# A change to a kernel

A Trainium2 kernel in raw Bass. Each change is traced through the code before it is run; then its result is given, and at the end why.

## The inputs

From the reference program:

~~~python
kernel_name = 'mk_seq_postln_d2_jaxref_r8_070d94'
~~~

The reference program's inputs, by name, type and shape:

~~~text
L0_attn_x: float32 [1, 2048, 128]
L0_attn_Wq: float32 [128, 1024]
L0_attn_Wk: float32 [128, 1024]
L0_attn_Wv: float32 [128, 1024]
L0_attn_Wo: float32 [1024, 128]
L0_attn_bo: float32 [128]
L0_ffn_W1: float32 [512, 128]
L0_ffn_b1: float32 [512]
L0_ffn_W2: float32 [128, 512]
L0_ffn_b2: float32 [128]
L1_attn_qkv_w: float32 [192, 128]
L1_attn_qkv_alpha: float32 [192, 1]
L1_attn_bias_q: float32 [1, 16, 1, 1]
L1_attn_bias_k: float32 [1, 16, 1, 1]
L1_attn_q_alpha: float32 [1, 16, 1, 1]
L1_attn_q_zp: float32 [1, 16, 1, 1]
L1_attn_k_alpha: float32 [1, 16, 1, 1]
L1_attn_k_zp: float32 [1, 16, 1, 1]
L1_attn_v_alpha: float32 [1, 16, 1, 1]
L1_attn_v_zp: float32 [1, 16, 1, 1]
L1_attn_attn_alpha: float32 [1, 16, 1, 1]
L1_attn_attn_zp: float32 [1, 16, 1, 1]
L1_attn_proj_w: float32 [128, 64]
L1_attn_proj_b: float32 [128]
L1_attn_proj_alpha: float32 [128, 1]
L1_ffn_Wg: float32 [128, 16]
L1_ffn_bg: float32 [16]
L1_ffn_W1: float32 [16, 128, 512]
L1_ffn_b1: float32 [16, 512]
L1_ffn_W2: float32 [16, 512, 128]
L1_ffn_b2: float32 [16, 128]
~~~

## The kernel

This version passes the check below. Parts that the changes do not touch are left out, as marked.

~~~python
from contextlib import ExitStack
import numpy as np
import concourse.bass as bass
from concourse import mybir
F32 = mybir.dt.float32
F16 = mybir.dt.float16
BF16 = mybir.dt.bfloat16
I32 = mybir.dt.int32
U32 = mybir.dt.uint32
ALU = mybir.AluOpType
ACT = mybir.ActivationFunctionType
AX = mybir.AxisListType.X
P = 128
S = 2048
D = 128
TILES = S // P
HEADS = 16
HD = 64
PAIRS = HEADS // 2
GROUPS = TILES // 4
RAW_MASK = -8e9
EXP_SCALE = 1.0 / 8.0
VW = 2 * HD + 1
VSTRIDE = VW + 1
ACC = HD + 2
BUFS = 3
# ... lines 27 to 46 stand in the diff
        self.keys = [(first, r[0], 0), (first + 1, r[1], second)]
        self.width = second + (4 - r[1]) * P
# ... lines 49 to 57 stand in the diff
        self.first = self.last = False
        self.ride = None
def max_jobs(pair, g):
    jobs = [Job("max", pair, g, [(r, c, 0, 512)]) for c in range(g) for r in range(4)]
    jobs.append(Job("max", pair, g, [(3, g, 0, 4 * P)]))
    jobs.append(Job("max", pair, g, [(0, g, 0, P), (2, g, P, 3 * P)]))
    jobs.append(Job("max", pair, g, [(1, g, 0, 2 * P)]))
    jobs[0].first = jobs[-1].last = True
    return jobs
def pair_jobs(pair):
# ... lines 68 to 85 stand in the diff
        end = pair * PAIR_UNITS + BEYOND
        for k, job in enumerate(jobs):
            at = begin + k * (end - begin) // len(jobs)
            plan[at].append(job)
            if job.kind == "max" and job.last:
                carrier = next(u for u in UNITS[at + 3:] if u.last and u.rider is None)
                assert carrier.index < pair * PAIR_UNITS + job.group * (job.group + 1) - 1
                carrier.rider = Job("shift", pair, job.group)
        begin = end
# ... lines 95 to 101 stand in the diff
            order.append(UNITS[i + 2])
    riders = 0
    for n, what in enumerate(order):
        what.buf, what.turns = n % BUFS, n // BUFS
        before = order[n - BUFS] if n >= BUFS else None
        what.after = before.rider if isinstance(before, Unit) else None
# ... lines 108 to 111 left out
    for n, job in enumerate(halved):
        job.place = n
    return {(job.pair, job.group): job for job in halved if job.kind == "kq"}
KQ = place_all()
class Memory:
    def __init__(self, nc, kept, ctx):
        def keep(name, shape, dt=F32):
            return kept.enter_context(nc.sbuf_tensor(name, shape, dt))
# ... lines 120 to 126 stand in the diff
        self.wo = keep("wo", [P, PAIRS, D])
        self.ffn_w1 = keep("ffn_w1", [P, 4, D])
        self.ffn_w2 = keep("ffn_w2", [P, 4 * D])
        self.ffn_b1 = keep("ffn_b1", [P, 4])
        self.xt_hi = sb("xt_hi", [P, S], F16)
        self.xt_lo = sb("xt_lo", [P, S], F16)
        self.w_hi = sb("w_hi", [P, 3, HEADS * HD], F16)
        self.w_lo = sb("w_lo", [P, 3, HEADS * HD], F16)
        self.corner = sb("corner", [P, 2, P], BF16)
# ... lines 136 to 225 stand in the diff
    spread = [[sem(f"spread{i}{c}") for c in range(4)] for i in range(3)]
    neg_max_ready = sem("neg_max_ready")
    ride_full, ride_placed = sem("ride_full"), sem("ride_placed")
    low_dve, low_pool = sem("low_dve"), sem("low_pool")
    weighed = sem("weighed")
# ... lines 231 to 246 left out
    with nc.Block() as block:
        @block.tensor
        def _(pe):
            def take(what):
                if what.turns > 0:
                    pe.wait_ge(free[what.buf], what.turns)
# ... lines 253 to 260 stand in the diff
                    o = out[:, k * 512:(k + 1) * 512]
                    pe.matmul(o, m.w_hi[:, k, w], m.xt_hi[:, c], start=True, stop=False)
                    pe.matmul(o, m.w_hi[:, k, w], m.xt_lo[:, c], start=False, stop=False)
                    last = pe.matmul(o, m.w_lo[:, k, w], m.xt_hi[:, c], start=False, stop=True)
# ... lines 265 to 270 stand in the diff
                    o = out[:, t * P:(t + 1) * P]
                    pe.matmul(o, m.xt_hi[:, tok], m.w_hi[:, 2, w], start=True, stop=False)
# ... lines 273 to 275 left out
            def maxima(job):
                out = take(job)
# ... lines 278 to 283 stand in the diff
                    for side in range(2):
                        rows = slice(side * HD, (side + 1) * HD)
# ... lines 286 to 288 left out
                    if c == g:
                        for h in range(2):
                            for side in range(2):
                                end = side * 512 + col + width
                                rows = slice(side * HD, (side + 1) * HD)
                                last = pe.matmul(out[:, end - P:end], m.half[rows, h, 0, :], m.half[rows, h, 1, :],
                                                 start=False, stop=(h == 1), skip_group_check=True)
                last.then_inc(full[job.buf], 1)
# ... lines 297 to 306 stand in the diff
                elif job.kind == "max":
                    maxima(job)
                else:
                    turn_shift(job)
            def scores(u):
# ... lines 312 to 318 stand in the diff
                    keys = slice(j * P, (j + 1) * P)
                    queries = slice((4 * u.group + r) * P, (4 * u.group + 4) * P)
# ... lines 321 to 325 left out
                if u.rider is not None:
                    job = u.rider
                    pe.wait_ge(neg_max_ready, 4 * job.pair + job.group + 1)
                    pe.matmul(out[0:8, 512:512 + P], m.neg_max[:, job.group % 2, :, :].rearrange("p a r -> p (a r)"),
                              m.ident16[:], start=True, stop=True).then_inc(ride_full, 1)
            def weigh(u):
# ... lines 332 to 339 stand in the diff
                        end = j == 4 * u.group + r
                        pe.matmul(acc[:, r, 0:HD + 1], hi[:, c], v[:, j, HD:VW], start=(j == 0 and r == 0), stop=False,
                                  skip_group_check=True)
                        pe.matmul(acc[:, r, 0:HD], hi[:, c], v[:, j, 0:HD], start=False, stop=False,
                                  skip_group_check=True)
# ... lines 345 to 350 stand in the diff
            scores(UNITS[1])
            for i in range(NU):
# ... lines 353 to 356 left out
                if i > 0:
                    weigh(UNITS[i - 1])
# ... lines 359 to 364 stand in the diff
                    for head in (2 * job.pair - 2, 2 * job.pair - 1):
                        act.wait_ge(spread[head % 3][job.group], spread_count(head))
# ... lines 367 to 369 left out
            def v_high(job):
                src = m.buf[job.buf].rearrange("p (t d) -> p t d", d=P)
                tiles = slice(8 * job.group, 8 * job.group + 8)
# ... lines 373 to 385 stand in the diff
            def exponents(u):
                i = u.index
                src = m.buf[u.buf][:, 0:u.width]
                act.wait_ge(full[u.buf], u.turns + 1)
                if i >= HI_RING:
                    act.wait_ge(weighed, i - HI_RING + 1)
                act.activation(m.prob_hi[i % HI_RING][:, 0:u.width], src, ACT.Exp, scale=EXP_SCALE)
                if i >= PROB_RING:
# ... lines 394 to 406 stand in the diff
                dve.tensor_tensor(m.kq_lo[:, :, c], m.buf[job.buf].rearrange("p (b n) -> p b n", b=2), m.kq_hi[:, :, c],
                                  ALU.subtract).then_inc(free[job.buf], 1)
            def v_low(job):
                src = m.buf[job.buf].rearrange("p (t d) -> p t d", d=P)
# ... lines 411 to 417 stand in the diff
            def maxima(job):
                g = job.group
                src = m.buf[job.buf].rearrange("p (b n) -> p b n", b=2)
# ... lines 421 to 428 left out
            def place_shift(job):
                if job.pair > 0:
                    for head in (2 * job.pair - 2, 2 * job.pair - 1):
                        dve.wait_ge(spread[head % 3][job.group], spread_count(head))
                if job.ride is None:
                    dve.wait_ge(full[job.buf], job.turns + 1)
                    dve.tensor_copy(m.shift[:, job.group, :], m.buf[job.buf][0:8, 0:P]).then_inc(free[job.buf], 1)
                else:
                    dve.wait_ge(ride_full, job.ride + 1)
                    dve.tensor_copy(m.shift[:, job.group, :], m.buf[job.buf][0:8, 512:512 + P]).then_inc(ride_placed, 1)
            def run(jobs, kinds):
# ... lines 440 to 446 stand in the diff
                    elif job.kind == "max":
                        maxima(job)
                    else:
                        place_shift(job)
            def low(u):
                i = u.index
                dve.wait_ge(free[u.buf], u.turns + 1)
                if i >= LOW_RING:
                    dve.wait_ge(weighed, i - LOW_RING + 1)
                c = slice(0, u.width)
                dve.tensor_tensor(m.prob_lo[i % LOW_RING][:, c], m.prob[i % PROB_RING][:, c], m.prob_hi[i % HI_RING][:, c],
                                  ALU.subtract).then_inc(low_dve, 1)
            def invert(u):
                dve.wait_ge(weighed, u.index + 1)
                dve.reciprocal(m.inv_sum[:, u.turn % 2, :], m.acc[u.turn % 2][:, :, HD]).then_inc(inv_ready, 1)
            def normalise(u):
                out = m.heads_out[:, 4 * u.group:4 * u.group + 4, u.head * HD:(u.head + 1) * HD]
                dve.wait_ge(inv_ready, u.turn + 1)
# ... lines 465 to 479 stand in the diff
                    normalise(UNITS[i - 2])
            invert(UNITS[NU - 1])
# ... lines 482 to 487 stand in the diff
                i = u.index
                pool.wait_ge(free[u.buf], u.turns + 1)
                if i >= LOW_RING:
                    pool.wait_ge(weighed, i - LOW_RING + 1)
                c = slice(0, u.width)
                pool.tensor_tensor(m.prob_lo[i % LOW_RING][:, c], m.prob[i % PROB_RING][:, c], m.prob_hi[i % HI_RING][:, c],
                                   ALU.subtract).then_inc(low_pool, 1)
        @block.sync
        def _(sp):
# ... lines 497 to 514 stand in the diff
                    sp.wait_ge(free[job.buf], job.turns + 1)
                else:
                    sp.wait_ge(ride_placed, job.ride + 1)
                if head > 2:
                    scored(head - 3)
                if job.kind == "kq":
# ... lines 521 to 534 stand in the diff
FF = 512
# ... lines 536 to 548 left out
class Chain:
    def __init__(self, engine, sem, base=0):
        self.engine, self.sem, self.base, self.count = engine, sem, base, 0
# ... lines 552 to 565 left out
class Tail:
    def __init__(self, nc, m, ctx):
        def sb(name, shape, dt=F32):
            return ctx.enter_context(nc.sbuf_tensor(name, shape, dt))
# ... lines 570 to 579 left out
        self.shift = sb("e_shift", [P, TILES])
# ... lines 581 to 584 left out
        self.ext1 = sb("ext1", [P, 2])
# ... lines 586 to 592 stand in the diff
        self.ones = sb("ones", [P, P])
# ... lines 594 to 600 left out
        self.sb = lambda name, shape, dt=F32: ctx.enter_context(self.nc.sbuf_tensor(name, shape, dt))
def load_expert(queue, t, ins, e):
    s = e % SLOTS
    queue.dma_start(t.ew1[:, s, :], ins["L1_ffn_W1"][e, :, :]).then_inc(t.w_loaded[s], 16)
    queue.dma_start(t.ew2[:, s, :, :], ins["L1_ffn_W2"][e, :, :].rearrange("(f p) n -> p f n", p=P))\
        .then_inc(t.w_loaded[s], 16)
def layer0_rest(nc, m, t, ins, early, sem):
    sb = t.sb
# ... lines 609 to 639 left out
    y_bank, down_bank = m.psum[:, 2, :], m.psum[:, 6, :]
# ... lines 641 to 643 left out
    halves = lambda bank: bank.bitcast(F16)
    loaded = sem("r_loaded")
    bo_loaded, b2_loaded, qkv_loaded = sem("bo_loaded"), sem("b2_loaded"), sem("qkv_loaded")
# ... lines 647 to 658 left out
    def pair(name):
# ... lines 660 to 663 left out
    x_turned, xt_done = pair("x_turned"), pair("xt_done")
# ... lines 665 to 668 left out
    LAST = GROUPS - 1
# ... lines 670 to 674 left out
    with nc.Block() as block:
# ... lines 676 to 681 stand in the diff
                    .then_inc(qkv_loaded, 16)
                sp.dma_start(t.b2_b[:], ins["L0_ffn_b2"].partition_broadcast(P)).then_inc(b2_loaded, 16)
                sp.dma_start(t.pb_b[:], ins["L1_attn_proj_b"].partition_broadcast(P)).then_inc(b2_loaded, 16)
# ... lines 685 to 691 left out
                for dst, src in loads:
                    sp.dma_start(dst, src).then_inc(loaded, 16)
# ... lines 694 to 697 left out
        def _(pe):
# ... lines 699 to 723 left out
            def turn_x(g, n):
                pe.wait_ge(x_hi_done[n], g + 1)
                pe.wait_ge(x_lo_done[n], g + 1)
                if n == 0 and g > 1:
                    pe.wait_ge(xt_done[1], g - 1)
                if n == 1 and g > 0:
                    pe.wait_ge(range_read, g)
                elif n == 1:
                    pe.wait_ge(xt_done[0], 2)
                for a, x in enumerate((x_hi[n], x_lo[n])):
                    for k in range(4):
                        last = pe.transpose(halves(x_bank)[:, a * G + k * P:a * G + (k + 1) * P], x[:, k, :], m.ident16[:])
                last.then_inc(x_turned[n], 1)
# ... lines 737 to 779 left out
            def step(g):
                ffn, norm, projection = g >= 0, g + 1 < GROUPS, g + 2 < GROUPS
                def half(j):
# ... lines 783 to 820 left out
        def _(act):
# ... lines 822 to 849 left out
            def step(g):
                ffn, norm, projection = g >= 0, g + 1 < GROUPS, g + 2 < GROUPS
                def half(j):
# ... lines 853 to 886 left out
        def _(dve):
            c = Chain(dve, prep)
            c.step(dve.memset(t.ones[:], 1.0))
            dve.wait_ge(early, 16 * 4)
            dve.tensor_reduce(part[:, 0:1], m.ffn_w1[:].rearrange("p a n -> p (a n)"), AX, ALU.add,
                              apply_absolute_value=True)
            dve.tensor_reduce(part[:, 1:2], m.ffn_w2[:], AX, ALU.add, apply_absolute_value=True).then_inc(sums_made, 1)
            dve.wait_ge(wo_hi_done, 1)
            dve.tensor_tensor(wo_lo[:], m.wo[:], wo_hi[:], ALU.subtract).then_inc(wo_lo_done, 1)
            dve.wait_ge(sums_added, 1)
            c.step(dve.tensor_scalar(gamma[:], down_bank[:, 0:2], 1.0 / (FF * D), EPS, ALU.mult, ALU.add))
# ... lines 898 to 908 stand in the diff
                c.mark(dve.tensor_scalar(qkv[:, k, :], qkv[:, k, :], qkv_ia[:, k, :], -8.0, ALU.mult, ALU.max))
# ... lines 910 to 912 left out
            def norm(g, n, x):
# ... lines 914 to 927 left out
                dve.tensor_tensor(x_lo[n][:], x, x_hi[n][:], ALU.subtract).then_inc(x_lo_done[n], 1)
# ... lines 929 to 932 left out
            def step(g):
# ... lines 934 to 940 stand in the diff
                    dve.tensor_tensor(x1b[n % 2][:], x1[:], t.b2_b[:].unsqueeze(1).broadcast_to([P, 4, D]), ALU.add)\
# ... lines 942 to 964 left out
        def _(pool):
            pool.sem_inc(y_read, 1)
            pool.wait_ge(scale_made, 1)
            count = 0
# ... lines 969 to 983 left out
            def step_of(g):
                ffn, projection = g >= 0, g + 2 < GROUPS
                def half(j):
# ... lines 987 to 1002 left out
    return pe.matmul(out, cols, ident, start=True, stop=True)
class Front:
    def __init__(self, m, t, sem, name):
        self.m, self.t = m, t
        self.asked, self.dev_done = sem(f"{name}_asked"), sem(f"{name}_dev_done")
        self.scale_ready = sem(f"{name}_scale_ready")
        self.x3_ready = sem(f"{name}_x3_ready")
        self.x3_turned, self.x3_placed = sem(f"{name}_x3_turned"), sem(f"{name}_x3_placed")
# ... lines 1011 to 1047 left out
def attention1_check(nc, m, t, sem):
    front = Front(m, t, sem, "c_front")
    sb = t.sb
    v = sb("v_row", [1, 2, P])
    mag = sb("mag", [1, 3, P])
    small = sb("small", [1, 8, HEADS])
# ... lines 1054 to 1056 left out
    t.rows_in = nc.dram_tensor("expert_rows", (S, ROW), F32, kind="Internal").ap()
    t.rows_out = nc.dram_tensor("expert_out", (S, D), F32, kind="Internal").ap()
    full, chain, asked, expd = (sem("c_full"), sem("c_chain"), sem("c_asked"), sem("c_exp"))
    with nc.Block() as block:
        @block.tensor
        def _(pe):
            for k in range(2):
                last = turn_rows(pe, m.psum[0:1, 4, k * P:(k + 1) * P], t.ext1[:, k:k + 1], m.ident[:])
            last.then_inc(full, 1)
            front.on_pe(pe)
        @block.vector
        def _(dve):
# ... lines 1069 to 1106 left out
        def _(pool):
            pool.memset(empty[:, :, 0:D], 0.0).then_inc(zero_done, 1)
            pool.memset(empty[:, :, D:ROW].bitcast(I32), 2 * S).then_inc(zero_done, 1)
            pool.memset(t.y1[:], 0.0).then_inc(zero_done, 1)
            pool.iota(t.x3[:, :, D:ROW].bitcast(I32), [[P, TILES], [1, 1]], base=0, channel_multiplier=1)\
                .then_inc(zero_done, 1)
        @block.sync
        def _(sp):
            sp.wait_ge(zero_done, 2)
            sp.dma_start(t.rows_in.rearrange("(e c) d -> c e d", c=P), empty[:]).then_inc(filled, 16)
            sp.dma_start(t.rows_out.rearrange("(e c) d -> c e d", c=P), empty[:, :, 0:D]).then_inc(filled, 16)
            sp.wait_ge(filled, 32)
        @block.scalar
        def _(act):
            front.on_act(act)
            act.wait_ge(asked, 1)
            act.activation(small[:, 2, :], small[:, 1, :], ACT.Exp).then_inc(expd, 1)
def attention1_general(nc, m, t, sem):
    sb = t.sb
    qt = t.free[0:Q1, 0:3 * S].rearrange("p (a n) -> p a n", n=S)
    vn = sb("g_vn", [P, TILES, Q1])
    rows = sb("g_rows", [1, 15, Q1])
# ... lines 1129 to 1139 left out
    at = t.free[:, 4 * S:5 * S]
# ... lines 1141 to 1154 left out
        def _(pool):
            taken = pool.value_load(t.bad[0:1, 0:1], min_val=0, max_val=1)
            with pool.If(taken):
                pool.memset(seln[:], 1.0).then_inc(pool_done, 1)
                pool.wait_ge(pool_done, 1)
                pool.affine_select(out=sel[:], in_=seln[:], compare_op=ALU.is_ge, fill=0.0, base=0,
                                   pattern=[[-H1, HEADS]], channel_multiplier=1).then_inc(pool_done, 1)
                pool.wait_ge(pool_done, 2)
                pool.affine_select(out=sel[:], in_=sel[:], compare_op=ALU.is_ge, fill=0.0, base=H1 - 1,
                                   pattern=[[H1, HEADS]], channel_multiplier=-1).then_inc(pool_done, 1)
# ... lines 1165 to 1217 left out
        def _(act):
            taken = act.value_load(t.bad[0:1, 0:1], min_val=0, max_val=1)
            with act.If(taken):
                with act.Fori(0, HEADS) as h:
                    with act.Fori(0, TILES) as i:
                        act.wait_ge(dve_done, h * (TILES * DVE1) + i * DVE1 + DVE0 + 5)
                        act.activation(e[:], flat(0), ACT.Exp, bias=nmax[:], accum_out=tot[:]).then_inc(act_done, 1)
                front.on_act(act)
# ... lines 1226 to 1310 left out
def experts(nc, m, t, ins, out, sem):
    sb = t.sb
    r = sb("e_r", [P, TILES, D])
    x3, stats, mv, var, dev, rstd, shift = t.x3, t.stats, t.mv, t.var, t.dev, t.rstd, t.shift
# ... lines 1315 to 1317 left out
    top = sb("e_top", [P, TILES, 8])
# ... lines 1319 to 1326 left out
    keep = sb("e_keep", [P, TILES])
    gate = sb("e_gate", [P, TILES])
    slot = sb("e_slot", [P, TILES])
# ... lines 1330 to 1341 left out
    loaded = sem("e_loaded")
    consts = sem("e_consts")
# ... lines 1344 to 1359 left out
    with nc.Block() as block:
# ... lines 1361 to 1381 left out
        def _(pool):
            pool.memset(onesb[:], 1.0).then_inc(consts, 1)
            pool.iota(iota[:], [[1, EXPERTS]], base=0, channel_multiplier=0,
                      allow_small_or_imprecise_dtypes=True).then_inc(consts, 1)
            pool.wait_ge(consts, 2)
            pool.affine_select(out=tri[:], in_=onesb[:], compare_op=ALU.is_ge, fill=0.0, base=0,
                               pattern=[[1, P]], channel_multiplier=-1).then_inc(consts, 1)
            pool.wait_ge(consts, 3)
            for k in range(TILES):
                pool.wait_ge(slots_ready, k // 4 + 1)
                pool.indirect_dma_start(rows_in, bass.IndirectOffsetOnAxis(slotu[:, k:k + 1], 0), x3[:, k, :], None,
                                        bounds_check=S - 1, oob_is_err=False).then_inc(scattered, 16)
            for e in range(EXPERTS):
                pool.wait_ge(down_done, e + 1)
                pool.indirect_dma_start(rows_out, bass.IndirectOffsetOnAxis(xe[:, e, D:D + 1].bitcast(U32), 0),
                                        ye[e % YE][:], None, bounds_check=S - 1, oob_is_err=False)\
                    .then_inc(y_sent[e % YE], 16)
        @block.scalar
        def _(act):
# ... lines 1401 to 1426 left out
        def _(pe):
            def count(g):
# ... lines 1429 to 1431 left out
                for k in range(4 * g + 3):
                    first = max(0, k + 1 - 4 * g)
# ... lines 1434 to 1475 left out
        def _(dve):
# ... lines 1477 to 1544 left out
def build(nc, ins, out):
    with ExitStack() as kept:
        def sem(name):
            return kept.enter_context(nc.semaphore(name))
# ... lines 1549 to 1556 stand in the diff
                      lambda c: attention1_general(nc, m, t, sem), lambda c: experts(nc, m, t, ins, out, sem)):
# ... lines 1558 to 1560 left out
def kernel(**inputs):
# ... lines 1562 to 1564 left out
    arrays, ins = {}, {}
    for name in INPUTS:
        a = np.ascontiguousarray(inputs[name])
        arrays[f"in_{name}"] = a
        ins[name] = nc.dram_tensor(f"in_{name}", a.shape, mybir.dt.from_np(a.dtype), kind="ExternalInput").ap()
# ... lines 1570 to 1573 left out
~~~

## The check

Each version is built for the chip and then run in the instruction-level simulator with its race detector on. The run must end, and the outputs must be finite and agree with the reference within bounds. A version can fail by a data race, a semaphore race, a deadlock, NaN or inf, wrong values, a read of memory that it has not written, or a refusal by the build. The simulator fills memory that was never written with NaN and refuses most reads of bytes that still belong to an earlier tile.

## Change 1, to the kernel above

~~~diff
--- before.py
+++ after.py
@@ -27,20 +27,17 @@
 HI_RING = 4
 LOW_RING = 3
 PROB_RING = 3
-CAUGHT_UP = 10
+CAUGHT_UP = 17
 BEYOND = 3
 END = 34
-KQ_DMAS = 6
+KQ_DMAS = 3
 class Unit:
-    def __init__(self, index):
-        self.index = index
-        self.head, within = divmod(index, UNITS_OF_HEAD)
-        self.pair, self.side = divmod(self.head, 2)
-        self.slot = self.head % 3
+    def __init__(self, index, head, within, turn):
+        self.index, self.head, self.turn = index, head, turn
+        self.slot = head % 3
         self.group, key_pair = SHAPES[within]
         self.first = key_pair == 0
         self.last = key_pair == 2 * self.group + 1
-        self.turn = self.head * GROUPS + self.group
         first = 2 * key_pair
         r = [max(0, j - 4 * self.group) for j in (first, first + 1)]
         second = 512 if r[0] == 0 else (4 - r[0]) * P
@@ -49,9 +46,17 @@
         self.rider = None
 SHAPES = [(g, k) for g in range(GROUPS) for k in range(2 * g + 2)]
 UNITS_OF_HEAD = len(SHAPES)
-UNITS = [Unit(i) for i in range(HEADS * UNITS_OF_HEAD)]
+PAIR_UNITS = 2 * UNITS_OF_HEAD
+def all_units():
+    order = [(head, g) for g in range(GROUPS) for head in range(2)]
+    order += [(head, g) for head in range(2, HEADS) for g in range(GROUPS)]
+    units = []
+    for turn, (head, g) in enumerate(order):
+        units += [Unit(len(units) + k, head, g * (g + 1) + k, turn) for k in range(2 * g + 2)]
+    return units
+UNITS = all_units()
 NU = len(UNITS)
-PAIR_UNITS = 2 * UNITS_OF_HEAD
+LAST = {u.head: u.index for u in UNITS}
 class Job:
     def __init__(self, kind, pair, group=0, blocks=()):
         self.kind, self.pair, self.group, self.blocks = kind, pair, group, blocks
@@ -68,18 +73,28 @@
     kq = [Job("kq", pair, c) for c in range(4)]
     v = [Job("v", pair, c) for c in range(2)]
     top = [max_jobs(pair, g) for g in range(GROUPS)]
-    if pair == 0:
-        shift = [Job("shift", pair, g) for g in range(GROUPS)]
-        return [kq[0:2] + top[0] + kq[2:3] + shift[0:1] + top[1] + kq[3:4] + shift[1:2] + v[0:1],
-                top[2] + v[1:2] + shift[2:3], top[3] + shift[3:4]]
     return (kq[0:1] + top[0][:-1] + kq[1:2] + top[0][-1:] + top[1][:-2] + kq[2:3] + top[1][-2:] + top[2][:-2]
             + kq[3:4] + top[2][-2:] + v + top[3])
+def first_jobs(plan):
+    x = [Job("x", 0, b) for b in range(4)]
+    kq = [Job("kq", 0, c) for c in range(4)]
+    v = [Job("v", 0, c) for c in range(2)]
+    top = [max_jobs(0, g) for g in range(GROUPS)]
+    shift = [Job("shift", 0, g) for g in range(GROUPS)]
+    plan[-1] = x[0:2] + kq[0:1] + top[0] + x[2:4] + shift[0:1] + kq[1:2]
+    plan[0] = top[1][0:4] + kq[2:3]
+    plan[1] = v[0:1] + top[1][4:7]
+    plan[2] = top[2][0:2] + shift[1:2] + top[2][2:3]
+    rest = top[2][3:7] + kq[3:4] + top[2][7:] + top[3][0:1] + shift[2:3] + top[3][1:2]
+    for k, job in enumerate(rest):
+        plan[3 + k * 6 // len(rest)].append(job)
+    plan[9] = v[1:2] + top[3][2:3]
+    for k, job in enumerate(top[3][3:]):
+        plan[10 + k * 6 // len(top[3][3:])].append(job)
+    plan[16] = shift[3:4]
 def job_plan():
     plan = {i: [] for i in range(-1, NU)}
-    plan[-1], early, late = pair_jobs(0)
-    for jobs, begin, steps in ((early, 0, 4), (late, 4, 6)):
-        for k, job in enumerate(jobs):
-            plan[begin + k * steps // len(jobs)].append(job)
+    first_jobs(plan)
     begin = CAUGHT_UP
     for pair in range(1, PAIRS):
         jobs = pair_jobs(pair)
@@ -95,7 +110,7 @@
     return plan
 PLAN = job_plan()
 def place_all():
-    order = list(PLAN[-1]) + UNITS[0:2]
+    order = [job for job in PLAN[-1] if job.kind != "x"] + UNITS[0:2]
     for i in range(NU):
         order += PLAN[i]
         if i + 2 < NU:
@@ -120,7 +135,6 @@
         def sb(name, shape, dt=F32):
             return ctx.enter_context(nc.sbuf_tensor(name, shape, dt))
         self.psum = kept.enter_context(nc.psum_tensor("psum", [P, 8, 512], F32))
-        self.x = keep("x", [P, TILES, D])
         self.heads_out = keep("heads_out", [P, TILES, HEADS * HD])
         self.ident = keep("ident", [P, P])
         self.ident16 = keep("ident16", [P, P], F16)
@@ -136,90 +150,28 @@
         self.identb, self.mask_ik = self.corner[:, 0, :], self.corner[:, 1, :]
         self.half = sb("half", [P, 2, 2, P], BF16)
         self.mask_ki = sb("mask_ki", [P, P], BF16)
-        self.kq_hi = sb("kq_hi", [P, 2, S], F16)
-        self.kq_lo = sb("kq_lo", [P, 2, S], F16)
-        self.k_hh = [sb(f"k_hh{i}", [P, S], F16) for i in range(3)]
-        self.q_hl = [sb(f"q_hl{i}", [P, S], F16) for i in range(3)]
-        self.k_l1 = [sb(f"k_l1{i}", [HD + 1, S], F16) for i in range(3)]
-        self.q_hm = [sb(f"q_hm{i}", [HD + 1, S], F16) for i in range(3)]
-        self.v = [sb(f"v{i}", [P, TILES, VSTRIDE], F16) for i in range(3)]
+        self.kq = sb("kq", [P, 4, S], F16)
+        self.kq_hi, self.kq_lo = self.kq[:, 0:2, :], self.kq[:, 2:4, :]
+        self.high = [sb(f"high{i}", [P, 2, S], F16) for i in range(3)]
+        self.mixed = [sb(f"mixed{i}", [HD + 1, 2, S], F16) for i in range(3)]
+        self.v = [sb(f"v{i}", [P, TILES, VSTRIDE], F16) for i in range(4)]
         self.part_max = sb("part_max", [P, 2, 2, 4, 4])
         self.neg_max = sb("neg_max", [P, 2, 2, 4], F16)
         self.shift = sb("shift", [8, GROUPS, P], F16)
-        self.prob = [sb(f"prob{i}", [P, 1024]) for i in range(PROB_RING)]
+        self.prob = [sb(f"prob{i}", [P, 1024])[:] for i in range(PROB_RING)]
         self.prob_hi = [sb(f"prob_hi{i}", [P, 1024], F16) for i in range(HI_RING)]
         self.prob_lo = [sb(f"prob_lo{i}", [P, 1024], F16) for i in range(LOW_RING)]
         self.inv_sum = sb("inv_sum", [P, 2, 4])
+        self.x = [self.prob[b].rearrange("p (t d) -> p t d", d=D) for b in range(2)]
         self.buf = [self.psum[:, 2 * b:2 * b + 2, :].rearrange("p b n -> p (b n)") for b in range(BUFS)]
         self.acc = [self.psum[:, 6 + b, 0:4 * ACC].rearrange("p (t n) -> p t n", n=ACC) for b in range(2)]
-def setup(nc, m, ins, early, sem):
-    wraw = [m.heads_out[:, t, :] for t in range(3)]
-    loaded, consts, turned, ready = sem("loaded"), sem("consts"), sem("turned"), sem("ready")
-    x_loaded = sem("x_loaded")
-    cast, moved = sem("cast"), sem("moved")
-    halves = sem("halves")
-    with nc.Block() as block:
-        @block.sync
-        def _(sp):
-            sp.dma_start(m.x[:], ins["L0_attn_x"].rearrange("a (t p) d -> p (a t) d", p=P)).then_inc(x_loaded, 16)
-            for t, n in enumerate(("L0_attn_Wk", "L0_attn_Wq", "L0_attn_Wv")):
-                sp.dma_start(wraw[t], ins[n]).then_inc(loaded, 16)
-            sp.dma_start(m.wo[:], ins["L0_attn_Wo"].rearrange("(a p) n -> p a n", p=P)).then_inc(early, 16)
-            sp.dma_start(m.ffn_w1[:], ins["L0_ffn_W1"].rearrange("(a p) n -> p a n", p=P)).then_inc(early, 16)
-            sp.dma_start(m.ffn_w2[:], ins["L0_ffn_W2"]).then_inc(early, 16)
-            with nc.allow_non_contiguous_dma("one small vector, once"):
-                sp.dma_start(m.ffn_b1[:], ins["L0_ffn_b1"].rearrange("(a p) -> p a", p=P)).then_inc(early, 16)
-            sp.wait_ge(consts, 8)
-            for side in range(2):
-                for h in range(2):
-                    sp.dma_start(m.half[side * HD:(side + 1) * HD, h, :, :], m.corner[h * HD:(h + 1) * HD, :, :])\
-                        .then_inc(halves, 16)
-            sp.wait_ge(halves, 64)
-        @block.gpsimd
-        def _(pool):
-            pool.memset(m.ident[:], 0.0).then_inc(consts, 1)
-            pool.memset(m.mask_ik, 0.0).then_inc(consts, 1)
-            pool.memset(m.mask_ki[:], 0.0).then_inc(consts, 1)
-            pool.wait_ge(consts, 3)
-            pool.affine_select(out=m.ident[:], in_=m.ident[:], compare_op=ALU.not_equal, fill=1.0,
-                               base=0, pattern=[[-1, P]], channel_multiplier=1).then_inc(consts, 1)
-            pool.affine_select(out=m.mask_ik, in_=m.mask_ik, compare_op=ALU.is_ge, fill=RAW_MASK,
-                               base=0, pattern=[[-1, P]], channel_multiplier=1).then_inc(consts, 1)
-            pool.affine_select(out=m.mask_ki[:], in_=m.mask_ki[:], compare_op=ALU.is_ge, fill=RAW_MASK,
-                               base=0, pattern=[[1, P]], channel_multiplier=-1).then_inc(consts, 1)
-            pool.wait_ge(consts, 4)
-            pool.tensor_scalar(m.ident16[:], m.ident[:], 1.0, None, ALU.mult).then_inc(consts, 1)
-            pool.tensor_scalar(m.identb, m.ident[:], 1.0, None, ALU.mult).then_inc(consts, 1)
-            for v in m.v:
-                pool.memset(v[:, :, 2 * HD:VW], 1.0).then_inc(consts, 1)
-        @block.tensor
-        def _(pe):
-            pe.wait_ge(consts, 4)
-            pe.wait_ge(x_loaded, 16)
-            for b in range(4):
-                for t in range(4):
-                    last = pe.transpose(m.psum[:, b, t * P:(t + 1) * P], m.x[:, 4 * b + t, :], m.ident[:])
-                last.then_inc(turned, 1)
-        @block.scalar
-        def _(act):
-            for b in range(4):
-                act.wait_ge(turned, b + 1)
-                act.activation(m.xt_hi[:, b * 512:(b + 1) * 512], m.psum[:, b, :], ACT.Copy).then_inc(cast, 1)
-            act.wait_ge(loaded, 48)
-            for t in range(3):
-                act.activation(m.w_hi[:, t, :], wraw[t], ACT.Copy).then_inc(cast, 1)
-        @block.vector
-        def _(dve):
-            for k in m.k_l1:
-                dve.memset(k[HD:HD + 1, :], 1.0).then_inc(moved, 1)
-            for b in range(4):
-                dve.wait_ge(cast, b + 1)
-                c = slice(b * 512, (b + 1) * 512)
-                dve.tensor_tensor(m.xt_lo[:, c], m.psum[:, b, :], m.xt_hi[:, c], ALU.subtract).then_inc(ready, 1)
-            for t in range(3):
-                dve.wait_ge(cast, 5 + t)
-                dve.tensor_tensor(m.w_lo[:, t, :], wraw[t], m.w_hi[:, t, :], ALU.subtract).then_inc(ready, 1)
-def attention(nc, m, sem):
+def attention(nc, m, ins, early, sem):
+    wraw = m.heads_out
+    x_loaded = [sem(f"x_loaded{b}") for b in range(4)]
+    first_w, rest_w = sem("first_w"), [sem(f"rest_w{t}") for t in range(3)]
+    consts, halves, ones = sem("consts"), sem("halves"), sem("ones")
+    x_turned, xt_high, xt_low = sem("x_turned"), sem("xt_high"), sem("xt_low")
+    w_high, w_low = sem("w_high"), sem("w_low")
     full = [sem(f"buf_full{b}") for b in range(BUFS)]
     free = [sem(f"buf_free{b}") for b in range(BUFS)]
     high_done = sem("high_done")
@@ -253,8 +205,21 @@
                 if what.after is not None:
                     pe.wait_ge(ride_placed, what.after.ride + 1)
                 return m.buf[what.buf]
+            def turn_x(job):
+                b = job.group
+                pe.wait_ge(x_loaded[b], 16)
+                if b > 1:
+                    pe.wait_ge(xt_low, b - 1)
+                for t in range(4):
+                    last = pe.transpose(m.psum[:, 6 + b % 2, t * P:(t + 1) * P], m.x[b // 2][:, 4 * (b % 2) + t, :], m.ident[:])
+                last.then_inc(x_turned, 1)
             def kq(job):
                 out = take(job)
+                if job.pair == 0:
+                    pe.wait_ge(xt_low, job.group + 1)
+                    pe.wait_ge(w_low, 1)
+                elif job.pair == 1:
+                    pe.wait_ge(w_low, 4)
                 c = slice(job.group * 512, (job.group + 1) * 512)
                 w = slice(job.pair * P, (job.pair + 1) * P)
                 for k in range(2):
@@ -265,6 +230,9 @@
                 last.then_inc(full[job.buf], 1)
             def values(job):
                 out = take(job)
+                if job.pair == 0:
+                    pe.wait_ge(xt_low, 2 * job.group + 2)
+                    pe.wait_ge(w_low, 2)
                 w = slice(job.pair * P, (job.pair + 1) * P)
                 for t in range(8):
                     tok = slice((8 * job.group + t) * P, (8 * job.group + t + 1) * P)
@@ -278,6 +246,8 @@
                 g = job.group
                 if job.first:
                     pe.wait_ge(high_done, KQ[job.pair, g].place + 1)
+                if job.first and job.pair == 0 and g == 0:
+                    pe.wait_ge(halves, 64)
                 for n, (r, c, col, width) in enumerate(job.blocks):
                     q = slice((4 * g + r) * P, (4 * g + r + 1) * P)
                     k = slice(c * 512, c * 512 + width)
@@ -297,10 +267,13 @@
             def turn_shift(job):
                 out = take(job)
                 pe.wait_ge(neg_max_ready, 4 * job.pair + job.group + 1)
+                pe.wait_ge(consts, 8)
                 pe.matmul(out[0:8, 0:P], m.neg_max[:, job.group % 2, :, :].rearrange("p a r -> p (a r)"), m.ident16[:],
                           start=True, stop=True).then_inc(full[job.buf], 1)
             def run(job):
-                if job.kind == "kq":
+                if job.kind == "x":
+                    turn_x(job)
+                elif job.kind == "kq":
                     kq(job)
                 elif job.kind == "v":
                     values(job)
@@ -312,7 +285,10 @@
                 out = take(u)
                 if u.first:
                     pe.wait_ge(spread[u.slot][u.group], spread_count(u.head))
-                k_hh, q_hl, k_l1, q_hm = m.k_hh[u.slot], m.q_hl[u.slot], m.k_l1[u.slot], m.q_hm[u.slot]
+                    if u.group == 0 and u.head < 3:
+                        pe.wait_ge(ones, u.head + 1)
+                k_hh, q_hl = m.high[u.slot][:, 0, :], m.high[u.slot][:, 1, :]
+                q_hm, k_l1 = m.mixed[u.slot][:, 0, :], m.mixed[u.slot][:, 1, :]
                 for j, r, col in u.keys:
                     n = (4 - r) * P
                     o = out[:, col:col + n]
@@ -332,8 +308,10 @@
                 wait_low(pe, u.index)
                 if u.first and u.turn > 1:
                     pe.wait_ge(acc_free, u.turn - 1)
+                elif u.first:
+                    pe.wait_ge(xt_low, 4)
                 hi, lo = m.prob_hi[u.index % HI_RING], m.prob_lo[u.index % LOW_RING]
-                acc, v = m.acc[u.turn % 2], m.v[u.slot]
+                acc, v = m.acc[u.turn % 2], m.v[u.head % 4]
                 for j, first, col in u.keys:
                     for r in range(first, 4):
                         c = slice(col + (r - first) * P, col + (r - first + 1) * P)
@@ -345,6 +323,7 @@
                         last = pe.matmul(acc[:, r, 0:HD + 1], lo[:, c], v[:, j, HD:VW], start=False, stop=end,
                                          skip_group_check=True)
                 last.then_inc(weighed, 1)
+            pe.wait_ge(consts, 4)
             for job in PLAN[-1]:
                 run(job)
             scores(UNITS[0])
@@ -359,6 +338,10 @@
             weigh(UNITS[NU - 1])
         @block.scalar
         def _(act):
+            def turn_high(job):
+                b = job.group
+                act.wait_ge(x_turned, b + 1)
+                act.activation(m.xt_hi[:, b * 512:(b + 1) * 512], m.psum[:, 6 + b % 2, :], ACT.Copy).then_inc(xt_high, 1)
             def kq_high(job):
                 c = slice(job.group * 512, (job.group + 1) * 512)
                 if job.pair > 0:
@@ -373,13 +356,15 @@
                 act.wait_ge(full[job.buf], job.turns + 1)
                 for side in range(2):
                     head = 2 * job.pair + side
-                    if head > 2:
-                        act.wait_ge(weighed, (head - 2) * UNITS_OF_HEAD)
-                    last = act.activation(m.v[head % 3][:, tiles, HD:2 * HD], src[:, :, side * HD:(side + 1) * HD], ACT.Copy)
+                    if head > 3:
+                        act.wait_ge(weighed, LAST[head - 4] + 1)
+                    last = act.activation(m.v[head % 4][:, tiles, HD:2 * HD], src[:, :, side * HD:(side + 1) * HD], ACT.Copy)
                 last.then_inc(high_done, 1)
             def high(jobs):
                 for job in jobs:
-                    if job.kind == "kq":
+                    if job.kind == "x":
+                        turn_high(job)
+                    elif job.kind == "kq":
                         kq_high(job)
                     elif job.kind == "v":
                         v_high(job)
@@ -394,13 +379,35 @@
                     wait_low(act, i - PROB_RING)
                 act.activation(m.prob[i % PROB_RING][:, 0:u.width], src, ACT.Exp, scale=EXP_SCALE)\
                     .then_inc(free[u.buf], 1)
-            high(PLAN[-1])
+            def rest_high(t):
+                c = slice(P if t < 2 else 0, HEADS * HD)
+                act.wait_ge(rest_w[t], 16)
+                act.activation(m.w_hi[:, t, c], wraw[:, t, c], ACT.Copy).then_inc(w_high, 1)
+            for t, n in enumerate(("L0_attn_Wk", "L0_attn_Wq")):
+                act.dma_start(wraw[:, t, 0:P], ins[n][:, 0:P]).then_inc(first_w, 16)
+            act.dma_start(wraw[:, 2, :], ins["L0_attn_Wv"]).then_inc(rest_w[2], 16)
+            for t, n in enumerate(("L0_attn_Wk", "L0_attn_Wq")):
+                act.dma_start(wraw[:, t, P:HEADS * HD], ins[n][:, P:HEADS * HD]).then_inc(rest_w[t], 16)
+            act.wait_ge(first_w, 32)
+            act.activation(m.w_hi[:, 0:2, 0:P], wraw[:, 0:2, 0:P], ACT.Copy).then_inc(w_high, 1)
+            cut = PLAN[-1].index(KQ[0, 0])
+            high(PLAN[-1][:cut])
+            rest_high(2)
+            high(PLAN[-1][cut:-1])
+            rest_high(0)
+            high(PLAN[-1][-1:])
+            rest_high(1)
             for i in range(NU):
                 exponents(UNITS[i])
                 if i > 0:
                     high(PLAN[i - 1])
         @block.vector
         def _(dve):
+            def turn_low(job):
+                b = job.group
+                c = slice(b * 512, (b + 1) * 512)
+                dve.wait_ge(xt_high, b + 1)
+                dve.tensor_tensor(m.xt_lo[:, c], m.psum[:, 6 + b % 2, :], m.xt_hi[:, c], ALU.subtract).then_inc(xt_low, 1)
             def kq_low(job):
                 c = slice(job.group * 512, (job.group + 1) * 512)
                 dve.wait_ge(high_done, job.place + 1)
@@ -411,7 +418,7 @@
                 tiles = slice(8 * job.group, 8 * job.group + 8)
                 dve.wait_ge(high_done, job.place + 1)
                 for side in range(2):
-                    v = m.v[(2 * job.pair + side) % 3]
+                    v = m.v[(2 * job.pair + side) % 4]
                     last = dve.tensor_tensor(v[:, tiles, 0:HD], src[:, :, side * HD:(side + 1) * HD], v[:, tiles, HD:2 * HD],
                                              ALU.subtract)
                 last.then_inc(free[job.buf], 1)
@@ -440,7 +447,9 @@
                 for job in jobs:
                     if job.kind not in kinds:
                         continue
-                    if job.kind == "kq":
+                    if job.kind == "x":
+                        turn_low(job)
+                    elif job.kind == "kq":
                         kq_low(job)
                     elif job.kind == "v":
                         v_low(job)
@@ -465,15 +474,18 @@
                 dve.tensor_tensor(out, m.acc[u.turn % 2][:, :, 0:HD],
                                   m.inv_sum[:, u.turn % 2, :].unsqueeze(2).broadcast_to([P, 4, HD]), ALU.mult)\
                     .then_inc(acc_free, 1)
-            run(PLAN[-1], ("kq", "v", "max", "shift"))
+            dve.memset(m.mixed[0][HD:HD + 1, 1, :], 1.0).then_inc(ones, 1)
+            run(PLAN[-1], ("x", "kq", "v", "max", "shift"))
             for i in range(NU):
                 if not on_pool(UNITS[i]):
                     low(UNITS[i])
                 if i > 1 and UNITS[i - 2].last:
                     invert(UNITS[i - 2])
-                if i > 0:
-                    run(PLAN[i - 1], ("kq", "v"))
-                run(PLAN[i], ("max", "shift"))
+                if i < CAUGHT_UP:
+                    run(PLAN[i], ("kq", "v", "max", "shift"))
+                else:
+                    run(PLAN[i - 1] if i > CAUGHT_UP else [], ("kq", "v"))
+                    run(PLAN[i], ("max", "shift"))
                 if i + 2 < NU and UNITS[i + 2].rider is not None:
                     place_shift(UNITS[i + 2].rider)
                 if i > 1 and UNITS[i - 2].last:
@@ -482,6 +494,34 @@
             normalise(UNITS[NU - 1])
         @block.gpsimd
         def _(pool):
+            pool.memset(m.ident[:], 0.0).then_inc(consts, 1)
+            pool.memset(m.corner[:, 1, :], 0.0).then_inc(consts, 1)
+            pool.memset(m.mask_ki[:], 0.0).then_inc(consts, 1)
+            pool.wait_ge(consts, 3)
+            pool.affine_select(out=m.ident[:], in_=m.ident[:], compare_op=ALU.not_equal, fill=1.0,
+                               base=0, pattern=[[-1, P]], channel_multiplier=1).then_inc(consts, 1)
+            pool.affine_select(out=m.corner[:, 1, :], in_=m.corner[:, 1, :], compare_op=ALU.is_ge, fill=RAW_MASK,
+                               base=0, pattern=[[-1, P]], channel_multiplier=1).then_inc(consts, 1)
+            pool.affine_select(out=m.mask_ki[:], in_=m.mask_ki[:], compare_op=ALU.is_ge, fill=RAW_MASK,
+                               base=0, pattern=[[1, P]], channel_multiplier=-1).then_inc(consts, 1)
+            pool.wait_ge(consts, 4)
+            pool.tensor_scalar(m.identb, m.ident[:], 1.0, None, ALU.mult).then_inc(consts, 1)
+            pool.tensor_scalar(m.ident16[:], m.ident[:], 1.0, None, ALU.mult).then_inc(consts, 1)
+            def low_weights(count, t, c):
+                pool.wait_ge(w_high, count)
+                pool.tensor_tensor(m.w_lo[:, t, c], wraw[:, t, c], m.w_hi[:, t, c], ALU.subtract).then_inc(w_low, 1)
+            low_weights(1, slice(0, 2), slice(0, P))
+            for v in m.v:
+                pool.memset(v[:, :, 2 * HD:VW], 1.0).then_inc(consts, 1)
+            pool.wait_ge(w_low, 1)
+            pool.wait_ge(consts, 12)
+            pool.wait_ge(ones, 1)
+            for n in (1, 2):
+                pool.memset(m.mixed[n][HD:HD + 1, 1, :], 1.0).then_inc(ones, 1)
+                pool.wait_ge(ones, n + 1)
+            low_weights(2, 2, slice(0, HEADS * HD))
+            low_weights(3, 0, slice(P, HEADS * HD))
+            low_weights(4, 1, slice(P, HEADS * HD))
             for u in UNITS:
                 if not on_pool(u):
                     continue
@@ -497,18 +537,15 @@
             def send_kq(head, c):
                 i, side = head % 3, head % 2
                 at, rows, done = slice(c * 512, (c + 1) * 512), slice(side * HD, (side + 1) * HD), spread[head % 3][c]
-                sp.dma_start(m.k_hh[i][0:HD, at], m.kq_hi[rows, 0, at]).then_inc(done, 16)
-                sp.dma_start(m.q_hl[i][0:HD, at], m.kq_hi[rows, 1, at]).then_inc(done, 16)
-                sp.dma_start(m.k_hh[i][HD:P, at], m.kq_hi[rows, 0, at]).then_inc(done, 16)
-                sp.dma_start(m.q_hl[i][HD:P, at], m.kq_lo[rows, 1, at]).then_inc(done, 16)
-                sp.dma_start(m.k_l1[i][0:HD, at], m.kq_lo[rows, 0, at]).then_inc(done, 16)
-                sp.dma_start(m.q_hm[i][0:HD, at], m.kq_hi[rows, 1, at]).then_inc(done, 16)
+                sp.dma_start(m.high[i][0:HD, :, at], m.kq[rows, 0:2, at]).then_inc(done, 16)
+                sp.dma_start(m.high[i][HD:P, :, at], m.kq[rows, 0:4:3, at]).then_inc(done, 16)
+                sp.dma_start(m.mixed[i][0:HD, :, at], m.kq[rows, 1:3, at]).then_inc(done, 16)
             def send_shift(head, g):
                 i, side = head % 3, head % 2
-                sp.dma_start(m.q_hm[i][HD:HD + 1, g * 512:(g + 1) * 512].rearrange("a (r n) -> a r n", n=P),
+                sp.dma_start(m.mixed[i][HD:HD + 1, 0, g * 512:(g + 1) * 512].rearrange("a (r n) -> a r n", n=P),
                              m.shift[4 * side:4 * side + 4, g, :]).then_inc(spread[i][g], 16)
             def scored(head):
-                u = UNITS[(head + 1) * UNITS_OF_HEAD - 1]
+                u = UNITS[LAST[head]]
                 sp.wait_ge(full[u.buf], u.turns + 1)
             def send(head, job):
                 if job.ride is None:
@@ -521,14 +558,28 @@
                     send_kq(head, job.group)
                 else:
                     send_shift(head, job.group)
+            for b in range(4):
+                src = ins["L0_attn_x"][:, 512 * b:512 * b + 512, :].rearrange("a (t p) d -> p (a t) d", p=P)
+                sp.dma_start(m.x[b // 2][:, 4 * (b % 2):4 * (b % 2) + 4, :], src).then_inc(x_loaded[b], 16)
+            sp.wait_ge(consts, 7)
+            for side in range(2):
+                for h in range(2):
+                    sp.dma_start(m.half[side * HD:(side + 1) * HD, h, :, :], m.corner[h * HD:(h + 1) * HD, :, :])\
+                        .then_inc(halves, 16)
             kept = [[], []]
             for i in range(-1, NU):
+                if i == PAIR_UNITS:
+                    sp.dma_start(m.wo[:], ins["L0_attn_Wo"].rearrange("(a p) n -> p a n", p=P)).then_inc(early, 16)
+                    sp.dma_start(m.ffn_w1[:], ins["L0_ffn_W1"].rearrange("(a p) n -> p a n", p=P)).then_inc(early, 16)
+                    sp.dma_start(m.ffn_w2[:], ins["L0_ffn_W2"]).then_inc(early, 16)
+                    with nc.allow_non_contiguous_dma("one small vector, once"):
+                        sp.dma_start(m.ffn_b1[:], ins["L0_ffn_b1"].rearrange("(a p) -> p a", p=P)).then_inc(early, 16)
                 made = [job for job in PLAN[i] if job.kind in ("kq", "shift")]
                 if 0 <= i < NU - 2 and UNITS[i + 2].rider is not None:
                     made.append(UNITS[i + 2].rider)
                 for side in range(2):
                     kept[side] += [(2 * job.pair + side, job) for job in made]
-                    while kept[side] and (kept[side][0][0] < 3 or i >= (kept[side][0][0] - 2) * UNITS_OF_HEAD - 2):
+                    while kept[side] and (kept[side][0][0] < 3 or i >= LAST[kept[side][0][0] - 3] - 1):
                         send(*kept[side].pop(0))
 ROUND = 12582912.0
 EPS = 1e-5
@@ -586,7 +637,8 @@
         self.row = sb("row", [1, 10, HEADS])
         self.aw_row = sb("aw_row", [1, 3 * Q1])
         self.bad = sb("bad", [1, 1], I32)
-        self.y1 = m.x
+        self.x = sb("x", [P, TILES, D])
+        self.y1 = self.x
         self.free = m.heads_out[:].rearrange("p t n -> p (t n)")
         self.x3t = self.free[:, 3 * S:4 * S]
         self.x3 = self.free[:, 5 * S:5 * S + TILES * ROW].rearrange("p (a n) -> p a n", n=ROW)
@@ -676,6 +728,7 @@
         @block.sync
         def _(sp):
             with nc.allow_non_contiguous_dma("small parameters, once"):
+                sp.dma_start(t.x[:], ins["L0_attn_x"].rearrange("a (t p) d -> p (a t) d", p=P)).then_inc(bo_loaded, 16)
                 sp.dma_start(t.bo_b[:], ins["L0_attn_bo"].partition_broadcast(P)).then_inc(bo_loaded, 16)
                 sp.dma_start(qkv[:], ins["L1_attn_qkv_w"].rearrange("(a p) n -> p a n", p=Q1)).then_inc(qkv_loaded, 16)
                 sp.dma_start(qkv_a[:], ins["L1_attn_qkv_alpha"].rearrange("(a p) n -> p a n", p=Q1))\
@@ -898,11 +951,11 @@
             dve.wait_ge(qkv_loaded, 32)
             dve.reciprocal(inv_gamma[:], gamma[:])
             dve.reciprocal(qkv_ia[:], qkv_a[:]).then_inc(scale_made, 1)
-            dve.wait_ge(bo_loaded, 16)
+            dve.wait_ge(bo_loaded, 32)
             for j in range(8):
                 low_o(dve, 0, j).then_inc(ot_lo_first, 1)
                 if j % 2:
-                    x = m.x[:, j // 2 * 4:j // 2 * 4 + 4, :]
+                    x = t.x[:, j // 2 * 4:j // 2 * 4 + 4, :]
                     dve.tensor_tensor(x, x, t.bo_b[:].unsqueeze(1).broadcast_to([P, 4, D]), ALU.add).then_inc(xb_done, 1)
             c = Chain(dve, chain)
             for k in range(3):
@@ -934,7 +987,7 @@
                 if g + 1 < GROUPS:
                     n = g + 1
                     dve.wait_ge(y_done, n + 1)
-                    dve.tensor_tensor(r[0][:], y_bank.rearrange("p (a n) -> p a n", n=D), m.x[:, n * 4:n * 4 + 4, :],
+                    dve.tensor_tensor(r[0][:], y_bank.rearrange("p (a n) -> p a n", n=D), t.x[:, n * 4:n * 4 + 4, :],
                                       ALU.add).then_inc(y_read, 1)
                     dve.wait_ge(y_read, n + 2)
                     norm(n, 0, x1[:])
@@ -1549,8 +1602,7 @@
         with ExitStack() as ctx:
             m = Memory(nc, kept, ctx)
             early = sem("early")
-            setup(nc, m, ins, early, sem)
-            attention(nc, m, sem)
+            attention(nc, m, ins, early, sem)
         t = Tail(nc, m, kept)
         t.w_loaded = [sem(f"w_loaded{i}") for i in range(SLOTS)]
         for phase in (lambda c: layer0_rest(nc, m, t, ins, early, sem), lambda c: attention1_check(nc, m, t, sem),
~~~

### Trace

1. The diff, in order.
- Constants: `CAUGHT_UP` 17, `KQ_DMAS` 3. `Unit` takes head and turn; heads 0 and 1 interleave by group; `LAST` is new.
- `first_jobs` spreads pair 0 over plan -1..16; "x" jobs are left out of the buffer order.
- Memory: `x` leaves `keep` and aliases `prob[0:2]`; `kq`, `high` and `mixed` merge tensors; `v` has 4 slots.
- `setup` and its barrier go. Its loads, transposes (PSUM banks 6, 7), casts and constants move into `attention`, with new semaphores.
- PE, ACT, DVE, Pool and SP gain the matching work; `early` loads move to i=40.
- Tail: `t.x` is loaded again under `bo_loaded`, now waited to 32.

2. Unit indices. Group 0 gives head 0 units 0-1 and head 1 units 2-3; group 1 gives 4-7 and 8-11; group 2 gives 12-17 and 18-23; group 3 gives 24-31 and 32-39. So LAST[0]=31, LAST[1]=39, LAST[2]=59. Later heads keep their old indices.

3. Do the merged tensors carry the right parts? `kq` slots are k_hi, q_hi, k_lo, q_lo. `0:2` gives k_hi, q_hi to the lower half of `high`; `0:4:3` gives slots 0 and 3, k_hi and q_lo, to the upper half. `1:3` gives q_hi, k_lo to `mixed`, read as q_hm and k_l1. The shift goes to row HD slot 0 and the ones to row HD slot 1. These match the six old copies.

4. Constants. Pool counts three memsets, three selects, identb (7), ident16 (8), four `v` memsets (12). PE waits 4 before transposing with `ident`. SP waits 7 before copying `corner`, whose two halves are then made. PE waits `halves` 64 in the first max job and 8 in `turn_shift`, both before `scores(UNITS[0])`, covering mask_ki and identb. Pool passes `consts` 12 before it raises `w_low` to 2, and `values` waits for 2, which orders the ones column of `v`. `ones` goes 1 by DVE, then 2 and 3 by Pool after its wait for 1; PE waits head+1. One order only.

5. Banks 6 and 7. x0 uses 6, x1 uses 7, x2 waits `xt_low` 1, x3 waits 2. DVE reads each bank only after ACT's `xt_high`. The first weigh of turns 0 and 1 waits `xt_low` 4. Closed. `prob[0]` is overwritten by exponents(0), which follows ACT's wait for `x_turned` 4.

6. Weights in `heads_out`. Does normalise overwrite raw weights still being read? Head 0, group 0 writes tiles 0-3, columns 0:64, over wraw t=0..2. Columns 0:128 of t=0,1 are read under `w_low` 1, and all of t=2 under `w_low` 2. PE waits 2 in v0 (plan 1) before weigh(0), and normalise follows `weighed`. Head 2 writes from column 128; kq of pair 1 makes PE wait `w_low` 4 first. ACT raises `w_high` 1, 2 (t=2), 3 (t=0), 4 (t=1), in the order Pool waits. Closed.

7. Start-up slots. The buffer order is kq0 n=0, top0 1-3, shift0 4, kq1 5, U0 6, U1 7, top1 8-11, kq2 12, U2 13, v0 14, top1 15-17, U3 18. Is v ready for weigh(0), with no barrier? n=17 reuses v0's buffer, so PE waits for v_low there, before U3 and weigh(0). v0 reads tiles 0-7 and waits `xt_low` 2; v1 waits 4.

8. Can that wait at n=17 deadlock? v_low needs ACT's high(PLAN[1]), after exponents(2), which needs U2 (n=13), issued earlier. DVE step 1 follows kq2's low in step 0, hence exponents(1). No cycle. kq3 at plan 5: DVE needs ACT after exponents(6), which needs U6 from PE step 4, weighed 3 and low 3; all earlier. In PLAN[-1], kq0_high waits only for Wv and kq0; x2 follows top0 on PE and DVE alike.

9. Group readiness. shift1 is in plan 2 and unit 4 is scored at the end of step 2. shift2 has k=10 of 12, plan 8; unit 12 is scored at step 10. shift3 is plan 16; unit 24 is scored at 22. top1 is 4+3=7, top2 2+1+4+4=11, top3 1+1+1+12=15, all jobs present. neg_max slots: group 2 finishes after shift0, group 3 after shift1 was placed on DVE.

10. Accumulators: weigh(4), turn 2, is at PE step 5 and needs normalise(U1), DVE step 3, which needs weigh(1) at PE step 2. No cycle.

11. DVE hand-over: steps 0-16 run all kinds; step 17 runs only max and shift of PLAN[17]; step 18 takes its kq. None is skipped or doubled.

12. Pair 1: 42 jobs over 17..42. Group ends fall at 19, 24, 31, 42; carriers are 23, 31, 39, 45, below the limits 39, 41, 45, 51. kq c0 at 17 waits the spreads of heads 0 and 1, complete for group 0; c3 at 30 follows shift3.

13. SP: head 3 is sent from i>=30 after unit 31's scores, before slot 0 is rewritten. Its data are needed at kq of pair 2 (step 43) and unit 60. Head 4 starts at 38. Could head 3's increments satisfy a wait for head 0 early? PE had already passed head 0's full counts, so that wait is met beforehand. Closed.

14. `v` ring: head 4 waits weighed 32, head 5 waits 40, at about step 66. Head 7 waits 80, at about 106. These cover the last readers of slots 0, 1 and 3.

15. Tail: both DMAs add to `bo_loaded`, and 32 covers both; `t.x` is written before `xb`. SBUF: attention loses 8192 bytes and gains 4160; the tail keeps its sum. Eight more semaphores; the total cannot be formed from the printed lines. `on_pool`, `wait_low` and `spread_count` are left out, so their use of removed fields cannot be shown. The Pool adds touch only SBUF.

16. Weighing: no fault is found. The riskiest new access is normalise over raw weights in `heads_out`, closed by `pe.wait_ge(w_low, 2)` and `pe.wait_ge(w_low, 4)`. The forecast is a pass, with residual doubt over slot deadlock and the unseen helpers.

Verdict before the run: it passes the check (chance of passing: 84 in 100).

### Result

The version passed the check. It also gave the right result on a Trainium2 chip.

## Why change 1 passed

A near version failed with a data race:

~~~text
RaceCondition: Serialization hazard (Pool instruction with Q7 core 4 writing SBUF partitions 64-79 then Pool instruction with Q7 core 0 writing SBUF partitions 64-79): the earlier instruction is Pool instruction #14 and engine Pool is only synchronized with Pool instructions through #9 when the current instruction issues; two Q7 cores both reading, or both writing, the same 16 SBUF partitions at the same time can corrupt data and hang the Pool engine (seen on trn2 hardware). Make the Pool engine wait for the earlier instruction's completion before it issues the current one.
Earlier instruction:
[cut]
~~~

From that version to this one:

~~~diff
--- before.py
+++ after.py
@@ -268,4 +268,5 @@
                 out = take(job)
                 pe.wait_ge(neg_max_ready, 4 * job.pair + job.group + 1)
+                pe.wait_ge(consts, 8)
                 pe.matmul(out[0:8, 0:P], m.neg_max[:, job.group % 2, :, :].rearrange("p a r -> p (a r)"), m.ident16[:],
                           start=True, stop=True).then_inc(full[job.buf], 1)
@@ -323,5 +324,5 @@
                                          skip_group_check=True)
                 last.then_inc(weighed, 1)
-            pe.wait_ge(consts, 7)
+            pe.wait_ge(consts, 4)
             for job in PLAN[-1]:
                 run(job)
@@ -481,7 +482,9 @@
                 if i > 1 and UNITS[i - 2].last:
                     invert(UNITS[i - 2])
-                if i > 0:
-                    run(PLAN[i - 1], ("kq", "v"))
-                run(PLAN[i], ("max", "shift"))
+                if i < CAUGHT_UP:
+                    run(PLAN[i], ("kq", "v", "max", "shift"))
+                else:
+                    run(PLAN[i - 1] if i > CAUGHT_UP else [], ("kq", "v"))
+                    run(PLAN[i], ("max", "shift"))
                 if i + 2 < NU and UNITS[i + 2].rider is not None:
                     place_shift(UNITS[i + 2].rider)
@@ -509,11 +512,13 @@
                 pool.tensor_tensor(m.w_lo[:, t, c], wraw[:, t, c], m.w_hi[:, t, c], ALU.subtract).then_inc(w_low, 1)
             low_weights(1, slice(0, 2), slice(0, P))
-            pool.wait_ge(ones, 1)
-            pool.memset(m.mixed[1][HD:HD + 1, 1, :], 1.0).then_inc(ones, 1)
             for v in m.v:
                 pool.memset(v[:, :, 2 * HD:VW], 1.0).then_inc(consts, 1)
+            pool.wait_ge(w_low, 1)
+            pool.wait_ge(consts, 12)
+            pool.wait_ge(ones, 1)
+            for n in (1, 2):
+                pool.memset(m.mixed[n][HD:HD + 1, 1, :], 1.0).then_inc(ones, 1)
+                pool.wait_ge(ones, n + 1)
             low_weights(2, 2, slice(0, HEADS * HD))
-            pool.wait_ge(ones, 2)
-            pool.memset(m.mixed[2][HD:HD + 1, 1, :], 1.0).then_inc(ones, 1)
             low_weights(3, 0, slice(P, HEADS * HD))
             low_weights(4, 1, slice(P, HEADS * HD))
~~~

The easiest place to break was the set of Pool memsets on `m.mixed[n][HD:HD + 1, 1, :]`. They start at partition 64, so core 0 writes partitions 64-79. In full-height Pool work that starts at partition 0, core 4 writes those partitions. The message supplies the rule: the later Pool instruction must wait for the earlier one's completion. The GPSIMD skill page agrees that consecutive Pool instructions are no barrier between cores.

The passing version waits for `w_low` 1 and `consts` 12, which cover `low_weights(1, ...)` and the four `v` memsets. `pool.wait_ge(ones, n + 1)` then completes each one-row memset before the next Pool work, including `low_weights(2, ...)`.

The near version issued the `mixed[2]` memset straight after `low_weights(2, 2, slice(0, HEADS * HD))`, with only `pool.wait_ge(ones, 2)` between them. That wait covers the `mixed[1]` memset, not the full-height subtraction. The gap of five between #9 and #14 fits `low_weights(1, ...)` after the `ident` select, the newest Pool instruction that `consts` 4 covers, so the later instruction is likely the `mixed[1]` memset, which is issued first. The message does not name the pair. The near version's `mixed[1]` memset had the same shape after `low_weights(1, ...)`, guarded only by `ones` 1, which DVE raises.

The trace in hindsight. The forecast was right, but step 4 only partly covered the decisive place. It listed `consts` 12 and the order of `ones`, yet never tested Pool cores meeting on partitions 64-79.

Step 13 is false in "Head 4 starts at 38". 38 is only the threshold LAST[1] - 1; pair 2's jobs first appear in plan 43, so nothing of head 4 can be sent before i=43.

Step 16 names the raw weights in `heads_out` as the riskiest access and leaves this hazard out. The result settles the doubts about slot deadlock and about the left-out `on_pool`, `wait_low` and `spread_count` for this run. Steps 7, 8 and 9 placed `scores` partly by left-out loop lines.

To carry over. When one-row Pool memsets starting at partition 64 are placed among full-height Pool instructions, check that Pool waits for the completion of each neighbour writing those partitions, before and after. A wait on another engine's increment that shows nothing of that neighbour, such as DVE's `ones` 1, or on an older Pool instruction does not cover it.
